# Edge-list setup: tile boundaries counted by matmul and spread across partitions, with an earlier signal that the GAT run maxima are ready

A Trainium2 kernel in raw Bass, reviewed for correctness before it was run.

## The reference

~~~python
import numpy as np
import jax
import jax.numpy as jnp
def _softmax(x, axis=-1):
    return jax.nn.softmax(x, axis=axis)
def _gelu(x):
    return jax.nn.gelu(x, approximate=True)
def _silu(x):
    return jax.nn.silu(x)
def _sigmoid(x):
    return jax.nn.sigmoid(x)
def _layernorm(x, axis=-1, eps=1e-05):
    m = jnp.mean(x, axis=axis, keepdims=True)
    v = jnp.var(x, axis=axis, keepdims=True)
    return (x - m) / jnp.sqrt(v + eps)
def _scatter_add(tgt, idx, src, axis=0):
    return tgt.at[idx].add(src)
def _segment_sum(src, seg, n):
    return jax.ops.segment_sum(src, seg, n)
kernel_name = 'mk_gnn_resnorm_d4_gnn_r32_555e2f'
def setup_inputs(seed: int=0):
    np.random.seed(seed)
    _w = jnp.asarray
    def _rec_inputs():
        import jax
        import jax.numpy as jnp
        _gk = jax.random.key(seed)
        x = -0.000202 + 1 * jax.random.normal(jax.random.fold_in(_gk, 1), (3125, 64), jnp.float32)
        src = jax.random.randint(jax.random.fold_in(_gk, 2), (50000,), 0, 3125, jnp.int32)
        dst = jnp.minimum((3125 * jax.random.uniform(jax.random.fold_in(_gk, 3), (50000,)) ** 2.0).astype(jnp.int32), 99999)
        _o = jnp.argsort(dst, stable=True)
        src = src[_o]
        dst = dst[_o]
        edge_type_65 = jax.random.randint(jax.random.fold_in(_gk, 13), (50000,), 0, 65, jnp.int32)
        edge_weight = jax.random.uniform(jax.random.fold_in(_gk, 14), (50000,), jnp.float32, 0.0, 1)
        return (x, src, dst, edge_type_65, edge_weight)
    x, src, dst, edge_type_65, edge_weight = _rec_inputs()
    def _L0_gnn_setup():
        import jax, jax.numpy as jnp
        import numpy as np
        N = 3125
        E = 50000
        F_IN = 64
        H = 8
        C = 8
        NEG_SLOPE = 0.2
        def gat_layer(x, src, dst, W, a_src, a_dst, b):
            h = (x @ W).reshape(N, H, C)
            alpha_s = jnp.einsum('nhc,hc->nh', h, a_src)
            alpha_d = jnp.einsum('nhc,hc->nh', h, a_dst)
            e = jax.nn.leaky_relu(alpha_s[src] + alpha_d[dst], NEG_SLOPE)
            m = jax.ops.segment_max(e, dst, num_segments=N)
            ex = jnp.exp(e - m[dst])
            denom = jax.ops.segment_sum(ex, dst, num_segments=N)
            alpha = ex / (denom[dst] + 1e-16)
            out = jax.ops.segment_sum(h[src] * alpha[:, :, None], dst, num_segments=N)
            return out.reshape(N, H * C) + b
        key = jax.random.key(seed)
        ks = jax.random.split(key, 14)
        x = jax.random.normal(ks[0], (N, F_IN), dtype=jnp.float32)
        edge_index = jax.random.randint(ks[1], (2, E), 0, N, dtype=jnp.int64)
        inp = {'x': x, 'edge_index': edge_index}
        s = 1.0 / np.sqrt(F_IN)
        for li, kbase in zip((1, 2, 3), (2, 6, 10)):
            inp[f'W{li}'] = jax.random.uniform(ks[kbase], (F_IN, H * C), jnp.float32, -s, s)
            inp[f'a_src{li}'] = jax.random.uniform(ks[kbase + 1], (H, C), jnp.float32, -s, s)
            inp[f'a_dst{li}'] = jax.random.uniform(ks[kbase + 2], (H, C), jnp.float32, -s, s)
            inp[f'b{li}'] = jnp.zeros((H * C,), jnp.float32)
        return inp
    _L0_gnn_all = _L0_gnn_setup()
    _L0_gnn_in = {k: v for k, v in _L0_gnn_all.items() if k in ('W1', 'a_src1', 'a_dst1', 'b1', 'W2', 'a_src2', 'a_dst2', 'b2', 'W3', 'a_src3', 'a_dst3', 'b3')}
    del _L0_gnn_all
    def _L1_gnn_setup():
        import jax, jax.numpy as jnp
        import numpy as np
        N, E, D, R, L = (50000, 18750, 64, 65, 2)
        def _rgcn_conv(x, src, dst, edge_type, W_r, W_root, b):
            n, d = x.shape
            r = W_r.shape[0]
            seg = dst * r + edge_type
            msg = x[src]
            agg = jax.ops.segment_sum(msg, seg, num_segments=n * r).reshape(n, r, d)
            cnt = jax.ops.segment_sum(jnp.ones((msg.shape[0],), x.dtype), seg, num_segments=n * r).reshape(n, r, 1)
            mean = agg / jnp.maximum(cnt, 1.0)
            out = jnp.einsum('nrd,rdk->nk', mean, W_r)
            return out + x @ W_root + b
        key = jax.random.key(seed)
        ks = jax.random.split(key, 10)
        x = jax.random.normal(ks[0], (N, D), dtype=jnp.float32)
        edge_index = jax.random.randint(ks[1], (2, E), 0, N, dtype=jnp.int64)
        edge_type = jax.random.randint(ks[2], (E,), 0, R, dtype=jnp.int64)
        s = 1.0 / np.sqrt(D)
        W = jax.random.normal(ks[3], (L, R, D, D), dtype=jnp.float32) * s
        root = jax.random.normal(ks[4], (L, D, D), dtype=jnp.float32) * s
        bias = jax.random.normal(ks[5], (L, D), dtype=jnp.float32) * 0.01
        res_W = jax.random.normal(ks[6], (L, D, D), dtype=jnp.float32) * s
        res_b = jax.random.normal(ks[7], (L, D), dtype=jnp.float32) * 0.01
        return {'x': x, 'edge_index': edge_index, 'edge_type': edge_type, 'W': W, 'root': root, 'bias': bias, 'res_W': res_W, 'res_b': res_b}
    _L1_gnn_all = _L1_gnn_setup()
    _L1_gnn_in = {k: v for k, v in _L1_gnn_all.items() if k in ('W', 'root', 'bias', 'res_W', 'res_b')}
    del _L1_gnn_all
    def _L2_gnn_setup():
        import jax, jax.numpy as jnp
        import numpy as np
        N_NODES = 3125
        N_EDGES = 37500
        D_FEAT = 64
        key = jax.random.key(seed)
        k1, k2, k3 = jax.random.split(key, 3)
        feat = jax.random.normal(k1, (N_NODES, D_FEAT), dtype=jnp.float32)
        eps = jnp.zeros((1,), dtype=jnp.float32)
        edge_src = jax.random.randint(k2, (N_EDGES,), 0, N_NODES, dtype=jnp.int32)
        edge_dst = jax.random.randint(k3, (N_EDGES,), 0, N_NODES, dtype=jnp.int32)
        return {'feat': feat, 'eps': eps, 'edge_src': edge_src, 'edge_dst': edge_dst}
    _L2_gnn_all = _L2_gnn_setup()
    _L2_gnn_in = {k: v for k, v in _L2_gnn_all.items() if k in ('eps',)}
    del _L2_gnn_all
    def _L3_gnn_setup():
        import jax, jax.numpy as jnp
        import numpy as np
        N_NODES = 3125
        N_EDGES = 50000
        D = 64
        BN_EPS = 1e-05
        def _bn(x, gamma, beta):
            mu = jnp.mean(x, axis=0)
            var = jnp.var(x, axis=0)
            return gamma * (x - mu) * jax.lax.rsqrt(var + BN_EPS) + beta
        key = jax.random.key(seed)
        ks = jax.random.split(key, 8)
        h = jax.random.normal(ks[0], (N_NODES, D), dtype=jnp.float32)
        edge_weight = jax.random.uniform(ks[1], (N_EDGES,), dtype=jnp.float32)
        src = jax.random.randint(ks[2], (N_EDGES,), 0, N_NODES)
        dst = jax.random.randint(ks[3], (N_EDGES,), 0, N_NODES)
        W1 = jax.random.normal(ks[4], (D, D), dtype=jnp.float32) * (1.0 / np.sqrt(D))
        W2 = jax.random.normal(ks[5], (D, D), dtype=jnp.float32) * (1.0 / np.sqrt(D))
        return {'h': h, 'edge_weight': edge_weight, 'src': src, 'dst': dst, 'W1': W1, 'b1': jnp.zeros((D,), jnp.float32), 'gamma1': jnp.ones((D,), jnp.float32), 'beta1': jnp.zeros((D,), jnp.float32), 'W2': W2, 'b2': jnp.zeros((D,), jnp.float32), 'gamma2': jnp.ones((D,), jnp.float32), 'beta2': jnp.zeros((D,), jnp.float32)}
    _L3_gnn_all = _L3_gnn_setup()
    _L3_gnn_in = {k: v for k, v in _L3_gnn_all.items() if k in ('W1', 'b1', 'gamma1', 'beta1', 'W2', 'b2', 'gamma2', 'beta2')}
    del _L3_gnn_all
    return {'x': x, 'src': src, 'dst': dst, 'edge_type_65': edge_type_65, 'edge_weight': edge_weight, 'L0_gnn_W1': _L0_gnn_in['W1'], 'L0_gnn_a_src1': _L0_gnn_in['a_src1'], 'L0_gnn_a_dst1': _L0_gnn_in['a_dst1'], 'L0_gnn_b1': _L0_gnn_in['b1'], 'L0_gnn_W2': _L0_gnn_in['W2'], 'L0_gnn_a_src2': _L0_gnn_in['a_src2'], 'L0_gnn_a_dst2': _L0_gnn_in['a_dst2'], 'L0_gnn_b2': _L0_gnn_in['b2'], 'L0_gnn_W3': _L0_gnn_in['W3'], 'L0_gnn_a_src3': _L0_gnn_in['a_src3'], 'L0_gnn_a_dst3': _L0_gnn_in['a_dst3'], 'L0_gnn_b3': _L0_gnn_in['b3'], 'L1_gnn_W': _L1_gnn_in['W'], 'L1_gnn_root': _L1_gnn_in['root'], 'L1_gnn_bias': _L1_gnn_in['bias'], 'L1_gnn_res_W': _L1_gnn_in['res_W'], 'L1_gnn_res_b': _L1_gnn_in['res_b'], 'L2_gnn_eps': _L2_gnn_in['eps'], 'L3_gnn_W1': _L3_gnn_in['W1'], 'L3_gnn_b1': _L3_gnn_in['b1'], 'L3_gnn_gamma1': _L3_gnn_in['gamma1'], 'L3_gnn_beta1': _L3_gnn_in['beta1'], 'L3_gnn_W2': _L3_gnn_in['W2'], 'L3_gnn_b2': _L3_gnn_in['b2'], 'L3_gnn_gamma2': _L3_gnn_in['gamma2'], 'L3_gnn_beta2': _L3_gnn_in['beta2']}
def reference(x, src, dst, edge_type_65, edge_weight, L0_gnn_W1, L0_gnn_a_src1, L0_gnn_a_dst1, L0_gnn_b1, L0_gnn_W2, L0_gnn_a_src2, L0_gnn_a_dst2, L0_gnn_b2, L0_gnn_W3, L0_gnn_a_src3, L0_gnn_a_dst3, L0_gnn_b3, L1_gnn_W, L1_gnn_root, L1_gnn_bias, L1_gnn_res_W, L1_gnn_res_b, L2_gnn_eps, L3_gnn_W1, L3_gnn_b1, L3_gnn_gamma1, L3_gnn_beta1, L3_gnn_W2, L3_gnn_b2, L3_gnn_gamma2, L3_gnn_beta2):
    import jax
    import jax.numpy as jnp
    def _L0_gnn_ref(x, edge_index, W1, a_src1, a_dst1, b1, W2, a_src2, a_dst2, b2, W3, a_src3, a_dst3, b3):
        import jax, jax.numpy as jnp
        import numpy as np
        N = 3125
        E = 50000
        F_IN = 64
        H = 8
        C = 8
        NEG_SLOPE = 0.2
        def gat_layer(x, src, dst, W, a_src, a_dst, b):
            h = (x @ W).reshape(N, H, C)
            alpha_s = jnp.einsum('nhc,hc->nh', h, a_src)
            alpha_d = jnp.einsum('nhc,hc->nh', h, a_dst)
            e = jax.nn.leaky_relu(alpha_s[src] + alpha_d[dst], NEG_SLOPE)
            m = jax.ops.segment_max(e, dst, num_segments=N)
            ex = jnp.exp(e - m[dst])
            denom = jax.ops.segment_sum(ex, dst, num_segments=N)
            alpha = ex / (denom[dst] + 1e-16)
            out = jax.ops.segment_sum(h[src] * alpha[:, :, None], dst, num_segments=N)
            return out.reshape(N, H * C) + b
        loop = jnp.arange(N, dtype=edge_index.dtype)
        src = jnp.concatenate([edge_index[0], loop])
        dst = jnp.concatenate([edge_index[1], loop])
        h = jax.nn.relu(gat_layer(x, src, dst, W1, a_src1, a_dst1, b1))
        h = jax.nn.relu(gat_layer(h, src, dst, W2, a_src2, a_dst2, b2))
        return gat_layer(h, src, dst, W3, a_src3, a_dst3, b3)
    def _L1_gnn_ref(x, edge_index, edge_type, W, root, bias, res_W, res_b):
        import jax, jax.numpy as jnp
        import numpy as np
        N, E, D, R, L = (50000, 18750, 64, 65, 2)
        def _rgcn_conv(x, src, dst, edge_type, W_r, W_root, b):
            n, d = x.shape
            r = W_r.shape[0]
            seg = dst * r + edge_type
            msg = x[src]
            agg = jax.ops.segment_sum(msg, seg, num_segments=n * r).reshape(n, r, d)
            cnt = jax.ops.segment_sum(jnp.ones((msg.shape[0],), x.dtype), seg, num_segments=n * r).reshape(n, r, 1)
            mean = agg / jnp.maximum(cnt, 1.0)
            out = jnp.einsum('nrd,rdk->nk', mean, W_r)
            return out + x @ W_root + b
        src, dst = (edge_index[0], edge_index[1])
        h = x
        for l in range(W.shape[0]):
            conv = _rgcn_conv(h, src, dst, edge_type, W[l], root[l], bias[l])
            conv = jax.nn.relu(conv)
            res = jax.nn.relu(h @ res_W[l] + res_b[l])
            h = conv + res
        return h
    def _L2_gnn_ref(feat, eps, edge_src, edge_dst):
        import jax, jax.numpy as jnp
        import numpy as np
        N_NODES = 3125
        N_EDGES = 37500
        D_FEAT = 64
        messages = feat[edge_src]
        neigh = jax.ops.segment_sum(messages, edge_dst, num_segments=N_NODES)
        return (1.0 + eps) * feat + neigh
    def _L3_gnn_ref(h, edge_weight, src, dst, W1, b1, gamma1, beta1, W2, b2, gamma2, beta2):
        import jax, jax.numpy as jnp
        import numpy as np
        N_NODES = 3125
        N_EDGES = 50000
        D = 64
        BN_EPS = 1e-05
        def _bn(x, gamma, beta):
            mu = jnp.mean(x, axis=0)
            var = jnp.var(x, axis=0)
            return gamma * (x - mu) * jax.lax.rsqrt(var + BN_EPS) + beta
        msg = h[src] * edge_weight[:, None]
        agg = jax.ops.segment_sum(msg, dst, num_segments=h.shape[0])
        x = agg + h
        x = jax.nn.relu(_bn(x @ W1 + b1, gamma1, beta1))
        x = jax.nn.relu(_bn(x @ W2 + b2, gamma2, beta2))
        return x
    edge_index = jnp.stack([src, dst])
    x = _layernorm(x + _L0_gnn_ref(x, edge_index, L0_gnn_W1, L0_gnn_a_src1, L0_gnn_a_dst1, L0_gnn_b1, L0_gnn_W2, L0_gnn_a_src2, L0_gnn_a_dst2, L0_gnn_b2, L0_gnn_W3, L0_gnn_a_src3, L0_gnn_a_dst3, L0_gnn_b3), axis=-1)
    x = _layernorm(x + _L1_gnn_ref(x, edge_index, edge_type_65, L1_gnn_W, L1_gnn_root, L1_gnn_bias, L1_gnn_res_W, L1_gnn_res_b), axis=-1)
    x = _layernorm(x + _L2_gnn_ref(x, L2_gnn_eps, src, dst), axis=-1)
    x = _layernorm(x + _L3_gnn_ref(x, edge_weight, src, dst, L3_gnn_W1, L3_gnn_b1, L3_gnn_gamma1, L3_gnn_beta1, L3_gnn_W2, L3_gnn_b2, L3_gnn_gamma2, L3_gnn_beta2), axis=-1)
    return x
_drawn_inputs = setup_inputs
def setup_inputs(seed=0):
    import zlib
    import numpy as np
    out = dict(_drawn_inputs(seed))
    spreads = {'L0_gnn_b1': (0.0, 0.585),
     'L0_gnn_b2': (0.0, 0.1),
     'L0_gnn_b3': (0.0, 0.1),
     'L3_gnn_b1': (0.0, 2.0),
     'L3_gnn_gamma1': (1.0, 0.2),
     'L3_gnn_beta1': (0.0, 0.1),
     'L3_gnn_b2': (0.0, 2.0),
     'L3_gnn_gamma2': (1.0, 0.2),
     'L3_gnn_beta2': (0.0, 0.1)}
    factors = {'L0_gnn_W1': 8.0,
     'L0_gnn_a_src1': 8.0,
     'L0_gnn_a_dst1': 23.539,
     'L0_gnn_a_src2': 8.0,
     'L0_gnn_a_dst2': 8.0,
     'L0_gnn_a_src3': 8.0,
     'L0_gnn_a_dst3': 28.843,
     'L1_gnn_bias': 8.0,
     'L1_gnn_res_b': 8.0}
    for name, (base, spread) in spreads.items():
        noise = np.random.default_rng([zlib.crc32(name.encode()), seed]).standard_normal(out[name].shape)
        drawn = base * np.exp(spread * noise) if base else spread * noise
        out[name] = jnp.asarray(drawn.astype(out[name].dtype))
    for name, factor in factors.items():
        out[name] = (out[name] * factor).astype(out[name].dtype)
    return out
~~~

## The kernel before

This version passed the check below.

Parts that the change does not touch are left out, as marked.

~~~python
from contextlib import ExitStack, contextmanager
import concourse.bass as bass
from concourse import mybir
F32 = mybir.dt.float32
I32 = mybir.dt.int32
BF16 = mybir.dt.bfloat16
ALU = mybir.AluOpType
ACT = mybir.ActivationFunctionType
X = mybir.AxisListType.X
P = 128
NODES, D = 3125, 64
EDGES = 50000
HEADS, C = 8, 8
REL = 65
TILES = -(-NODES // P)
LAST = NODES - (TILES - 1) * P
CHUNKS = -(-EDGES // P)
EB = -(-CHUNKS // P)
STEPS = CHUNKS + TILES
HALF = 8
ITERS = STEPS // (2 * HALF)
RUN = 2 * HALF
SL = STEPS * P // RUN
PITCH, PERBANK = 84, 6
BANKS = -(-TILES // PERBANK)
CW = REL + 2
PIECES = 16
WIDE = CW * D // PIECES
GROUPS = [(t, min(4, TILES - t)) for t in range(0, TILES, 4)]
NEVER = 4000.0
BIG = 1.0e30
EPS = 1e-5
# ... lines 33 to 56 left out
        base = self.total
        self.loop_at = (reg, first, per, base)
        yield
        assert self.total == base + per, (self.total - base, per)
        self.total = base + (last - first) * per
        self.loop_at = None
def build(nc, a, out):
    with ExitStack() as ctx:
        def sb(name, shape, dt=F32):
            return ctx.enter_context(nc.sbuf_tensor(name, shape, dt))
        def sem(name):
            return ctx.enter_context(nc.semaphore(name))
        def dram(name, shape, dt=F32):
            return nc.dram_tensor(name, shape, dt).ap()
        arena = sb("arena", [P, 2 * REL * D + 3 * CW * D // 2])
        raw = arena[:, 0:4 * EB * P].bitcast(I32).rearrange("p (q b e) -> p q b e", q=4, b=EB)
        lists = arena[:, 4 * EB * P:8 * EB * P].rearrange("p (q b e) -> p q b e", q=4, b=EB)
        pick = arena[:, 8 * EB * P:8 * EB * P + EB * STEPS].rearrange("p (b s) -> p b s", b=EB)
        both_T = arena[:, 0:2 * SL].rearrange("p (i a e) -> p i a e", a=2, e=P)
        smax = arena[:, 2 * SL:3 * SL].rearrange("p (i e) -> p i e", e=P)
        key_s = arena[:, 0:SL].rearrange("p (s h) -> p s h", h=HEADS)
        key_T = arena[:, 3 * SL:4 * SL].rearrange("p (i e) -> p i e", e=P)
        flags = arena[:, 2 * SL:3 * SL].rearrange("p (i e) -> p i e", e=P)
        stage = arena[:, 0:2 * REL * D].rearrange("p (s c) -> p s c", s=2)
        w_full = arena[:, 0:CW * D]
        w_halves = slice(0, CW * D // 2), slice(CW * D // 2, CW * D)
        w_part = [arena[:, 2 * REL * D + n * CW * D // 2:2 * REL * D + (n + 1) * CW * D // 2].bitcast(BF16)
                  for n in range(3)]
        ring = sb("ring", [P, 2, HALF, D + HEADS])
        onehot = sb("onehot", [P, 2, HALF, P])
        onehot_h = onehot[:].rearrange("p a s n -> p (a s n)").bitcast(BF16).rearrange(
            "p (q n k) -> p q n k", q=4, k=HALF)
        onehot_T = sb("onehot_T", [P, 2, HALF, P], BF16)
        msg = sb("msg", [P, 2, HALF, D + 2 * HEADS])
        relhot = sb("relhot", [P, 2, REL, HALF], BF16)
        relsel = msg[:].rearrange("p a s c -> p (a s c)")[:, 0:2 * HALF * REL].rearrange("p (a s c) -> p a s c", a=2, c=REL)
        gz = sb("gz", [P, 2, HALF, HEADS])
        idx_now = sb("idx_now", [P, 2, HALF], I32)
# ... lines 95 to 104 left out
        msg4 = work[:, 0:4 * HALF * (D + 2 * HEADS)].rearrange("p (q s c) -> p q s c", q=4, s=HALF)
        msg3 = arena[:, 3 * SL:3 * SL + 6 * HALF * (D + 2 * HEADS)].bitcast(BF16).rearrange(
            "p (q m s c) -> p q m s c", q=4, m=3, s=HALF)
        first_end, last_end, ahead, behind, carry_f, carry_b = (
            work[0:HEADS, n * STEPS:(n + 1) * STEPS] for n in range(6))
        small = sb("small", [P, 6, TILES * HEADS])
        iota = sb("iota", [P, P])
        ident = sb("ident", [P, P])
        ident_h = sb("ident_h", [P, P], BF16)
        ones = sb("ones", [P, P])
        iota_k = sb("iota_k", [P, P, HALF], BF16)
        iota_rel = sb("iota_rel", [P, REL, HALF], BF16)
        iota_s = onehot[:].rearrange("p a s n -> p (a s n)")[:, 0:STEPS]
        part = sb("part", [P, 1])
        zero = sb("zero", [1, P])
        node_of = sb("node_of", [P, STEPS])
        key = msg[:].rearrange("p a s c -> p (a s c)")[:, EB * P:EB * P + STEPS]
        rel_of = sb("rel_of", [P, STEPS], BF16)
        node_h = sb("node_h", [P, STEPS], BF16)
        weight = sb("weight", [P, STEPS])
        count = sb("count", [P, STEPS])
        inv_degree = sb("inv_degree", [P, TILES])
        tile_of = sb("tile_of", [P, STEPS])
        tmp_s, tmp_s2 = (onehot[:].rearrange("p a s n -> p (a s n)")[:, n * STEPS:(n + 1) * STEPS]
                         for n in (1, 2))
        src_idx = sb("src_idx", [P, STEPS], I32)
        rel_idx = sb("rel_idx", [P, STEPS], I32)
        place = sb("place", [1, STEPS], I32)
        ends = sb("ends", [P, TILES - 1])
        joins = sb("joins", [P, SL + 1], BF16)
        joins_back = sb("joins_back", [P, ITERS, P], BF16)
        in_first = sb("in_first", [P, SL], BF16)
        in_last = sb("in_last", [P, SL], BF16)
        goes_on, pass_f, pass_b = (sb(n, [HEADS, STEPS]) for n in ("goes_on", "pass_f", "pass_b"))
        shift = sb("shift", [HEADS, 2 * P - HEADS])
        run_max = sb("run_max", [P, 2, P])
        logits_now = sb("logits_now", [P, 2, P])
        weights_now = sb("weights_now", [P, 2, P])
        carries = sb("carries", [P, 2, ITERS])
        cols = sb("cols", [P, 1])
        wn = sb("wn", [D, D])
        vecs = sb("vecs", [P, 4, D])
        eps1 = sb("eps1", [P, 1])
        xT = sb("xT", [D, 2, 4, P])
        x3s = sb("x3s", [P, 3 * D], BF16)
        x3T = sb("x3T", [P, 2, 2, P], BF16)
        st = sb("st", [P, 8, D])
        ps = ctx.enter_context(nc.psum_tensor("ps", [P, 8, 512], F32))
# ... lines 153 to 164 left out
        def of_bank(m, b, col, n):
            k = min(PERBANK, TILES - b * PERBANK)
            v = m[:, b * 512:b * 512 + k * PITCH].rearrange("p (t c) -> p t c", c=PITCH)
            return v[:, :, col:col + n], slice(b * PERBANK, b * PERBANK + k)
        HV = 2 * ITERS
# ... lines 170 to 174 left out
        class Round:
            def __init__(self, n, name, kind, layer=0):
# ... lines 177 to 185 left out
                if kind == "gat":
# ... lines 187 to 195 left out
                    self.to_heads_out = signal("to_heads_out", ITERS * m)
                    self.scanned = signal("scanned", m)
                    self.ends_T = signal("ends_T", m)
                    self.carried = signal("carried", m)
# ... lines 200 to 215 left out
                    signal("proj_" + k, len(GROUPS) * n) for k in ("turned", "xT", "made", "out"))
        gats = [(Projection(l, f"gat{l}_w"), Round(l, f"gat{l}", "gat", l)) for l in range(3)]
        bns = [Projection(3 + l, f"bn{l}_w") for l in range(2)]
        def bank_of(slot, n):
            return (n + 2 * slot) % 7
        class Expansion:
            def __init__(self, l):
                self.w = signal(f"rel{l}_w")
                self.vec = signal(f"rel{l}_vec")
                self.inp = signal("exp_in", l)
                self.xs, self.tr, self.xT = (signal("exp_" + k, TILES * l) for k in ("xs", "turned", "xT"))
                self.mm = signal("exp_made", 9 * TILES * l)
                self.out_v = signal("exp_out_v", 6 * TILES * l)
                self.out_a = signal("exp_out_a", 4 * TILES * l)
        rels = [(Expansion(l), Round(3 + l, f"rel{l}", "rel", l)) for l in range(2)]
        gin, wgin = Round(5, "gin", "sum"), Round(6, "wgin", "weighted")
        w_cast, w_rest = sem("w_cast"), sem("w_rest")
        loaded, lists_loaded, pads_set = sem("loaded"), sem("lists_loaded"), sem("pads_set")
        const_ready, ends_counted, ends_summed = sem("const_ready"), sem("ends_counted"), sem("ends_summed")
        ones_ready = sem("ones_ready")
        picks_ready, picked, edge_lists_ready = sem("picks_ready"), sem("picked"), sem("edge_lists_ready")
        keys_ready, keys_T, keys_out = sem("keys_ready"), sem("keys_T"), sem("keys_out")
        key_ends = sem("key_ends")
        bn_part, bn_total, bn_done = sem("bn_part"), sem("bn_total"), sem("bn_done")
        var_ready, std_ready = sem("var_ready"), sem("std_ready")
        x_final, out_written = sem("x_final"), sem("out_written")
        v_own = sem("v_own")
        gather_begun, tile_begun = sem("gather_begun"), sem("tile_begun")
        block = ctx.enter_context(nc.Block())
        def every(v, n=D):
            return v.rearrange("(a n) -> a n", a=1).broadcast_to([P, n])
        def halves(eng, body, last=ITERS):
            body(0, 0, True)
            body(0, 1, True)
            with eng.Fori(1, last) as i:
                body(i, 0, False)
                body(i, 1, False)
        def halves_by_four(eng, body, before=None, last=HV // 4):
            for b in range(4):
                body(b // 2, b % 2, b, b, True)
            with eng.Fori(1, last) as j:
                with (before(j) if before else ExitStack()):
                    for b in range(4):
                        body(j * 2 + b // 2, b % 2, j * 4 + b, b, False)
        def tiles_by_two(eng, body):
            body(0, 0, True)
            body(1, 1, True)
            with eng.Fori(1, TILES // 2) as i:
                body(i * 2, 0, False)
                body(i * 2 + 1, 1, False)
            body(TILES - 1, 0, False, True)
        @block.sync
        def _(sp):
# ... lines 269 to 272 left out
            sp.dma_start(eps1[:], every(a["L2_gnn_eps"], 1)).then_inc(loaded, 16)
            full, rest = (EB - 1) * P * P, EDGES // P - (EB - 1) * P
            for q, n in enumerate(("dst", "src", "edge_type_65", "edge_weight")):
                o = raw[:, q] if q < 3 else lists[:, 3]
                sp.dma_start(o[:, 0:EB - 1, :],
                             a[n][0:full].rearrange("(b p e) -> p b e", p=P, e=P)).then_inc(lists_loaded, 16)
                sp.dma_start(o[0:rest, EB - 1, :],
                             a[n][full:full + rest * P].rearrange("(p e) -> p e", e=P)).then_inc(lists_loaded, 16)
                sp.dma_start(o[rest:rest + 1, EB - 1, 0:EDGES % P],
                             a[n][full + rest * P:].rearrange("(a e) -> a e", a=1)).then_inc(lists_loaded, 16)
            for pj, r in gats:
# ... lines 284 to 348 left out
        def _(pool):
            ok = dict(allow_small_or_imprecise_dtypes=True)
            pool.iota(iota[:], pattern=[[1, P]], base=0, channel_multiplier=0, **ok).then_inc(const_ready, 1)
            pool.iota(iota_k[:], pattern=[[1, P], [0, HALF]], base=0, channel_multiplier=0, **ok).then_inc(const_ready, 1)
            pool.iota(iota_rel[:], pattern=[[1, REL], [0, HALF]], base=0, channel_multiplier=0, **ok).then_inc(const_ready, 1)
            pool.iota(shift[:], pattern=[[1, 2 * P - HEADS]], base=HEADS - P, channel_multiplier=-1, **ok).then_inc(const_ready, 1)
            pool.iota(iota_s, pattern=[[1, STEPS]], base=0, channel_multiplier=0, **ok).then_inc(const_ready, 1)
            pool.iota(part[:], pattern=[[0, 1]], base=0, channel_multiplier=1, **ok).then_inc(const_ready, 1)
            def gather(r, table, width):
                if r.kind == "rel":
# ... lines 359 to 362 left out
                def body(i, q, peeled):
                    r.staged.wait(pool, i * 2 + (q + 1))
                    pool.sem_inc(gather_begun, 1)
                    for k in range(HALF):
                        pool.indirect_dma_start(
# ... lines 368 to 398 left out
        def _(act):
# ... lines 400 to 419 left out
            for pj, r in gats:
# ... lines 421 to 423 left out
                if r.layer == 0:
                    stage_half(r, 1, 1)
                    for g in range(0, ITERS, 4):
                        n = min(4, ITERS - g)
                        act.wait_ge(keys_T, g // 4 + 1)
                        act.copy(key_T[:, g:g + n, :], ps[:, 5 + g // 4 % 2, 0:n * P].rearrange("p (i e) -> p i e", e=P))\
                           .then_inc(keys_out, 1)
                def body(i, q, peeled, ahead=True):
                    if ahead:
                        if not (peeled and q == 0):
# ... lines 434 to 440 left out
                def heads_out(i):
                    r.to_heads.wait(act, i + 1)
                    act.copy(both_T[:, bass.ds(i, 1)].squeeze(1), both_ps).then_inc(r.to_heads_out.sem, 1)
                body(0, 0, True, ahead=r.layer > 0)
                body(0, 1, True)
                with act.Fori(1, ITERS - 1) as i:
                    body(i, 0, False)
# ... lines 448 to 483 left out
                for b in range(4):
                    parts(ITERS - 2 + b // 2, b % 2, HV - 4 + b, b, False, True)
                mids(HV - 1, 3)
            rels[0][0].w.wait(act, 16 * 6)
# ... lines 488 to 504 left out
            for ex, r in rels:
# ... lines 506 to 513 left out
                def body(t, slot, peeled, last=False):
# ... lines 515 to 518 left out
                    for n in (1, 3, 5, 7):
                        ex.mm.wait(act, t * 9 + (n + 1))
                        act.copy(stage[:, slot, n * 512:(n + 1) * 512], ps[:, bank_of(slot, n), :]).then_inc(ex.out_a.sem, 1)
                        if n == 3 and not last:
                            turned_out(t + 1, 1 - slot)
                parts_out(0, True)
                turned_out(0, 0)
                tiles_by_two(act, body)
# ... lines 527 to 536 left out
        def _(pe):
            def project(pj, src):
# ... lines 539 to 548 left out
                for g, (t, n) in enumerate(GROUPS):
                    if g + 1 < len(GROUPS):
                        turn(g + 1)
                    pj.xT.wait(pe, g + 1)
                    if g >= 2:
                        pj.out.wait(pe, g - 1)
                    for k in range(n):
                        ins = pe.matmul(ps[:, (7, 4)[g % 2], k * D:(k + 1) * D], xT[:, g % 2, k, :], wn[:], start=True, stop=True)
                    ins.then_inc(pj.mm.sem, 1)
            def clear_sums():
                for b in range(BANKS):
                    pe.matmul(ps[:, b, :], zero[:], zero[:].unsqueeze(1).broadcast_to([1, 4, P]), start=True, stop=False, skip_group_check=True)
            def places(i, q):
                return nc.values_load_multi_w_load_instructions(
                    place[0:1, bass.ds(i * (2 * HALF) + q * HALF, HALF)], engines=(mybir.EngineType.PE,),
                    min_val=0, max_val=(BANKS - 1) * 512 + (PERBANK - 1) * PITCH,
                    skip_runtime_bounds_check_because="a step's tile is a count of TILES - 1 comparisons, "
                                                      "so its place is one of the TILES places")[1]
            pe.wait_ge(ones_ready, 1)
            pe.wait_ge(ends_counted, 1)
            pe.matmul(ps[:, 7, 0:TILES - 1], ones[:], ends[:], start=True, stop=True).then_inc(ends_summed, 1)
            pe.wait_ge(picks_ready, 1)
            for q in range(4):
                for b in range(EB):
                    ins = pe.matmul(ps[:, q, 0:STEPS], lists[:, q, b, :], pick[:, b, :],
                                    start=b == 0, stop=b == EB - 1)
            ins.then_inc(picked, 1)
            def by_head(bank, m):
                for j in range(RUN):
                    ins = pe.matmul(ps[0:HEADS, bank, j:STEPS:RUN], ident[:, j * HEADS:(j + 1) * HEADS], m,
                                    start=True, stop=True, skip_group_check=True)
                return ins
            def by_pair(bank, m):
                for j in range(RUN):
                    at = (RUN - 1 - j) * HEADS
                    ins = pe.matmul(ps[:, bank, 0:ITERS], shift[:, at:at + P], m[:, j:STEPS:RUN],
                                    start=j == 0, stop=j == RUN - 1)
                return ins
            for pj, r in gats:
# ... lines 588 to 602 left out
                def look(i, q, peeled):
# ... lines 604 to 610 left out
                    if r.layer == 0:
                        for k in range(HALF):
                            pe.matmul(flat[:, bass.ds(at[k], REL)], onehot_h[:, q, :, k], relhot[:, q, :, k],
                                      start=False, stop=False, skip_group_check=True)
                    if r.layer != 1 and not (peeled and q == 0):
                        r.taken.wait(pe, i * 2 + q)
# ... lines 617 to 619 left out
                    for k in range(HALF):
# ... lines 621 to 624 left out
                        for m in range(3):
                            ins = pe.matmul(o[:, 0:n], onehot_T[:, q, k, :], nodeq[:, m, bass.ds(at[k], n)],
                                            start=m == 0, stop=m == 2, skip_group_check=True)
                    ins.then_inc(r.looked.sem, 1)
                def turn_logits(i):
# ... lines 630 to 634 left out
                    ins.then_inc(r.to_heads.sem, 1)
                look(0, 0, True)
                look(0, 1, True)
                with pe.Fori(1, ITERS) as i:
                    look(i, 0, False)
                    turn_logits(i - 1)
                    look(i, 1, False)
                turn_logits(ITERS - 1)
                r.scanned.wait(pe, 1)
                by_head(5, smax[:, :, 0])
                by_head(6, smax[:, :, P - 1]).then_inc(r.ends_T.sem, 1)
# ... lines 646 to 657 left out
                def add(i, q, b, slot, peeled, last=False):
# ... lines 659 to 662 left out
                    for k in range(HALF):
                        for m in range(3):
                            ins = pe.matmul(flat[:, bass.ds(at[k], D + 2 * HEADS)], onehot_h[:, slot, :, k],
                                            msg3[:, slot, m, k, :], start=False, stop=False, skip_group_check=True)
                    ins.then_inc(r.summed.sem, 1)
                turn_weights(0)
                turn_weights(1)
                halves_by_four(pe, add, last=HV // 4 - 1)
                for b in range(4):
                    add(ITERS - 2 + b // 2, b % 2, HV - 4 + b, b, False, True)
            def add_gathered(r, before):
                before.acc_read.wait(pe, 1)
                clear_sums()
                def add(i, q, peeled):
# ... lines 677 to 679 left out
                    for k in range(HALF):
                        ins = pe.matmul(flat[:, bass.ds(at[k], D)], onehot[:, q, k, :], ring[:, q, k, 0:D],
                                        start=False, stop=False, skip_group_check=True)
                    ins.then_inc(r.summed.sem, 1)
                halves(pe, add)
            for ex, r in rels:
# ... lines 686 to 691 left out
                def next_tile(t):
                    ex.xs.wait(pe, t + 1)
                    pe.sem_inc(tile_begun, 1)
                    pe.transpose(x3_ps[:, 0, :], x3s[:, 0:2 * D], ident_h[:])
                    pe.transpose(x3_ps[:, 1, :], x3s[:, D:3 * D], ident_h[:]).then_inc(ex.tr.sem, 1)
                next_tile(0)
                def body(t, slot, peeled, last=False):
                    zeroth = isinstance(t, int) and t == 0
                    ex.xT.wait(pe, t + 1)
                    for n in range(9):
# ... lines 702 to 705 left out
                        if n >= 7 or not zeroth:
                            if k % 2:
                                ex.out_a.wait(pe, t * 4 + (k // 2 + 1 - 4 * o))
                            else:
                                ex.out_v.wait(pe, t * 6 + (6 * (k == 8) or k // 2 + 1) - 6 * o)
                        m = min(512, CW * D - n * 512)
                        for k, turned in ((0, 0), (1, 0), (2, 1)):
                            ins = pe.matmul(ps[:, bank_of(slot, n), 0:m], x3T[:, slot, turned, :], w_part[k][:, n * 512:n * 512 + m],
# ... lines 714 to 723 left out
            for l, pj in enumerate(bns):
                project(pj, y)
                for n in range(2):
                    pe.wait_ge(bn_part, 2 * l + n + 1)
                    pe.matmul(ps[:, 6, 256 + n * D:256 + (n + 1) * D], ones[:], st[:, 2 * n, :], start=True, stop=True)\
                      .then_inc(bn_total, 1)
        @block.vector
        def _(v):
            own_order = Order(v, v_own)
            then, done, wait = own_order.then, own_order.done, own_order.wait
            wide = [P, TILES, D]
            done(v.memset(x[:, TILES - 1, :], 0.0))
            done(v.memset(raw[:, 0], int(NEVER)))
            done(v.memset(raw[:, 1:3], 0))
            done(v.memset(lists[:, 3], 0.0))
            wait()
            v.memset(zero[:], 0.0).then_inc(pads_set, 1)
            done(v.memset(ones[:], 1.0))
            done(v.memset(tile_of[:], 0.0))
            done(v.memset(goes_on[:, 0:1], -BIG))
            done(v.memset(pass_b[:, STEPS - 1:STEPS], -BIG))
            done(v.memset(nodeq[:], 0.0))
            v.wait_ge(const_ready, 6)
            then(v.tensor_scalar(ident[:], iota[:], part[:, 0:1], None, ALU.is_equal))
            done(v.tensor_scalar(shift[:], shift[:], 0.0, None, ALU.is_equal))
            then(v.tensor_copy(ident_h[:], ident[:]))
            v.memset(ends[:], 0.0).then_inc(ones_ready, 1)
            v.wait_ge(lists_loaded, 16 * 12)
            done(v.tensor_copy(lists[:, 0:2], raw[:, 0:2]))
            then(v.scalar_tensor_tensor(lists[:, 2], raw[:, 1], float(REL), raw[:, 2], ALU.mult, ALU.add))
            dsts = lists[:, 0].rearrange("p b e -> p (b e)")
            below = msg[:].rearrange("p a b c -> p (a b c)")[:, 0:EB * P]
            for t in range(TILES - 1):
                then(v.tensor_scalar(below, dsts, float((t + 1) * P), None, ALU.is_lt))
                then(v.tensor_reduce(ends[:, t:t + 1], below, X, ALU.add))
            v.sem_inc(ends_counted, 1)
            v.wait_ge(ends_summed, 1)
            then(v.tensor_scalar(ends[:], ps[:, 7, 0:TILES - 1], 1.0 / P, CHUNKS - 0.5, ALU.mult, ALU.min))
            then(v.tensor_tensor(ends[:], ends[:], iota[:, 0:TILES - 1], ALU.add))
            for t in range(TILES - 1):
                then(v.scalar_tensor_tensor(tile_of[:], iota_s, ends[:, t:t + 1], tile_of[:], ALU.is_gt, ALU.add))
            then(v.tensor_scalar(tmp_s, tile_of[:], float(PITCH), None, ALU.mult))
            for b in range(1, BANKS):
                then(v.tensor_scalar(tmp_s2, tile_of[:], float(PERBANK * b), float(512 - PERBANK * PITCH),
                                     ALU.is_ge, ALU.mult))
                then(v.tensor_tensor(tmp_s, tmp_s, tmp_s2, ALU.add))
            then(v.tensor_copy(place[:], tmp_s[0:1, :]))
            then(v.tensor_tensor(tmp_s2, iota_s, tile_of[:], ALU.subtract))
            for b in range(EB):
                then(v.tensor_scalar(pick[:, b, :], tmp_s2, part[:, 0:1], float(b * P), ALU.subtract, ALU.is_equal))
            v.sem_inc(picks_ready, 1)
            v.wait_ge(picked, 1)
            dst_ps, src_ps, rel_ps, w_ps = (ps[:, q, 0:STEPS] for q in range(4))
            then(v.scalar_tensor_tensor(node_of[:], tile_of[:], -float(P), dst_ps, ALU.mult, ALU.add))
            then(v.tensor_scalar(tmp_s, node_of[:], 0.0, None, ALU.is_ge))
            then(v.scalar_tensor_tensor(tmp_s2, node_of[:], float(P), tmp_s, ALU.is_lt, ALU.mult))
            then(v.scalar_tensor_tensor(key, dst_ps, 1.0, tmp_s2, ALU.add, ALU.mult))
            then(v.tensor_copy(tmp_s, src_ps))
            done(v.scalar_tensor_tensor(rel_of[:], tmp_s, -float(REL), rel_ps, ALU.mult, ALU.add))
            done(v.tensor_copy(src_idx[:], src_ps))
            done(v.tensor_copy(rel_idx[:], rel_ps))
            done(v.tensor_copy(weight[:], w_ps))
            then(v.tensor_copy(key_s, key.unsqueeze(2).broadcast_to([P, STEPS, HEADS])))
            v.sem_inc(keys_ready, 1)
            then(v.tensor_scalar(tmp_s, node_of[:], 1.0, None, ALU.add))
            then(v.tensor_tensor(tmp_s, tmp_s, tmp_s2, ALU.mult))
            then(v.tensor_scalar(node_h[:], tmp_s, -1.0, None, ALU.add))
            v.sem_inc(edge_lists_ready, 1)
            wait()
            def segments():
# ... lines 794 to 807 left out
                then(v.tensor_scalar(single, single, -BIG, None, ALU.mult))
                done(v.tensor_tensor(pass_f[:], goes_on[:], single, ALU.min))
                then(v.tensor_tensor(pass_b[:, 0:STEPS - 1], goes_on[:, 1:], single[:, 0:STEPS - 1], ALU.min))
            def one_hots(at, q, scale=None):
                for k in range(HALF):
                    c = lambda m: m[:, bass.ds(at + k, 1)]
                    if scale is None:
                        ins = v.tensor_scalar(onehot[:, q, k, :], iota[:], c(node_of), None, ALU.is_equal)
                    else:
                        ins = v.tensor_scalar(onehot[:, q, k, :], iota[:], c(node_of), c(scale),
                                              ALU.is_equal, ALU.mult)
                return ins
            def one_hots_h(at, slot):
                return v.tensor_tensor(onehot_h[:, slot], iota_k[:],
                                       node_h[:, bass.ds(at, HALF)].unsqueeze(1).broadcast_to([P, P, HALF]), ALU.is_equal)
            def project(pj, dst, bias=None):
                pj.w.wait(v, 64)
# ... lines 825 to 856 left out
            def read_sums(r, dst, n):
# ... lines 858 to 861 left out
                wait()
                v.sem_inc(r.acc_read.sem, 1)
            v.wait_ge(loaded, 48)
            h_of, as_of = ht[:, :, 0:D], ht[:, :, D:D + HEADS]
            sm = [small[:, k, :].rearrange("p (t h) -> p t h", h=HEADS) for k in range(6)]
            for pj, r in gats:
                v.sem_inc(pj.inp.sem, 1)
                project(pj, h_of)
                for k, o in ((0, as_of), (1, sm[0])):
# ... lines 871 to 876 left out
                in_parts(w1[:, :, 0:2 * HEADS], 0)
                v.sem_inc(r.table_ready.sem, 1)
                if r.layer == 0:
                    segments()
                def mark(half, q, free):
# ... lines 882 to 885 left out
                    if r.layer < 2:
                        done(ins)
                        ins = v.tensor_tensor(relhot[:, q], iota_rel[:],
                                              rel_of[:, bass.ds(at, HALF)].unsqueeze(1).broadcast_to([P, REL, HALF]),
                                              ALU.is_equal)
                    ins.then_inc(r.hot.sem, 1)
                def take(i, q):
# ... lines 893 to 897 left out
                    if r.layer == 1:
                        pieces = [(k, min(PERBANK, HALF - k), ps[:, 2 * q + k // PERBANK, 0:PERBANK * PITCH]
                                   .rearrange("p (s c) -> p s c", c=PITCH)) for k in range(0, HALF, PERBANK)]
                    else:
# ... lines 902 to 927 left out
                    m = both_T[:, bass.ds(i, 1)].squeeze(1)
                    then(v.tensor_tensor(run_max[:, 0], m[:, 0], m[:, 1], ALU.max))
                    then(v.tensor_tensor_scan(run_max[:, 1, ::-1], joins_back[:, bass.ds(i, 1)].squeeze(1), run_max[:, 0, ::-1],
                                              -BIG, ALU.add, ALU.max))
                    then(v.tensor_tensor_scan(smax[:, bass.ds(i, 1)].squeeze(1), joins[:, bass.ds(i * P, P)], run_max[:, 1],
                                              -BIG, ALU.add, ALU.max))
                per_half = {0: 3, 1: 1 + 4 * 2 + 1, 2: 2}[r.layer]
                mark(0, 0, None)
                mark(1, 1, None)
                take(0, 0)
                with v.Fori(1, ITERS) as i, own_order.loop(i, 1, ITERS, 2 * per_half + (5 if r.layer == 0 else 3)):
                    mark(i * 2, 0, i * 2 - 1)
                    take(i - 1, 1)
                    mark(i * 2 + 1, 1, i * 2)
                    take(i, 0)
                    scan(i - 1)
                take(ITERS - 1, 1)
                scan(ITERS - 1)
                wait()
                if r.layer == 0:
                    for b in range(BANKS):
                        m, ts = of_bank(flat, b, 0, REL)
                        done(v.tensor_copy(u[:, ts, 0:REL], m))
                    wait()
                    then(v.tensor_reduce(inv_degree[:], u[:, :, 0:REL], X, ALU.add))
                    then(v.tensor_scalar(inv_degree[:], inv_degree[:], 1.0, None, ALU.max))
                    then(v.reciprocal(inv_degree[:], inv_degree[:]))
                    in_parts(u[:, :, 0:REL], 2 * HEADS)
                if r.layer == 1:
                    then(v.tensor_scalar(count[:], count[:], 1.0, None, ALU.max))
                    then(v.reciprocal(count[:], count[:]))
                v.sem_inc(r.acc_clear.sem, 1)
                v.sem_inc(r.scanned.sem, 1)
                r.ends_T.wait(v, 1)
                done(v.tensor_copy(first_end, ps[0:HEADS, 5, 0:STEPS]))
                done(v.tensor_copy(last_end, ps[0:HEADS, 6, 0:STEPS]))
                done(v.memset(carry_f[:, 0:1], -BIG))
                then(v.memset(carry_b[:, STEPS - 1:STEPS], -BIG))
                done(v.tensor_tensor_scan(ahead, pass_f[:], last_end, -BIG, ALU.add, ALU.max))
                then(v.tensor_tensor_scan(behind[:, ::-1], pass_b[:, ::-1], first_end[:, ::-1], -BIG, ALU.add, ALU.max))
                done(v.tensor_tensor(carry_f[:, 1:], ahead[:, 0:STEPS - 1], goes_on[:, 1:], ALU.add))
                then(v.tensor_tensor(carry_b[:, 0:STEPS - 1], behind[:, 1:], goes_on[:, 1:], ALU.add))
                v.sem_inc(r.carried.sem, 1)
                r.carries_T.wait(v, 1)
                then(v.tensor_copy(carries[:], ps[:, 5:7, 0:ITERS]))
                def maxima(i):
                    m = smax[:, bass.ds(i, 1)].squeeze(1)
                    for n, block in enumerate((in_first, in_last)):
                        ins = v.scalar_tensor_tensor(m, block[:, bass.ds(i * P, P)], carries[:, n, bass.ds(i, 1)], m,
                                                     ALU.add, ALU.max)
                        if n == 0:
# ... lines 979 to 1005 left out
                for b in range(4):
                    weigh(ITERS - 2 + b // 2, b % 2, HV - 4 + b, b, False, True)
                low(HV - 3, 1)
                low(HV - 2, 2)
# ... lines 1010 to 1014 left out
                then(v.tensor_tensor(sm[0], ex, exs, ALU.add))
                then(v.tensor_scalar(sm[1], sm[0], 0.5, None, ALU.is_lt))
                then(v.tensor_tensor(sm[2], exs, sm[1], ALU.add))
                then(v.tensor_tensor(sm[3], ex, sm[2], ALU.add))
# ... lines 1019 to 1025 left out
                if r.layer < 2:
                    then(v.tensor_scalar(y[:], y[:], 0.0, None, ALU.max))
                v.sem_inc(r.finished.sem, 1)
            then(v.tensor_tensor(w1, x[:], y[:], ALU.add))
            layernorm(1)
# ... lines 1031 to 1054 left out
            for ex_, r in rels:
# ... lines 1056 to 1059 left out
                then(v.tensor_tensor(low, w1, mid, ALU.subtract))
                v.sem_inc(ex_.inp.sem, 1)
                def body(t, slot, peeled, last=False):
                    if not peeled:
# ... lines 1064 to 1079 left out
                then(v.scalar_tensor_tensor(y[:], w1, 0.0, w2, ALU.max, ALU.add))
                v.sem_inc(r.finished.sem, 1)
            then(v.tensor_tensor(w1, x[:], y[:], ALU.add))
            layernorm(2)
            v.sem_inc(gin.table_ready.sem, 1)
            sum_round(gin, None)
            then(v.tensor_scalar(small[:, 0, 0:1], eps1[:, 0:1], 1.0, None, ALU.add))
            then(v.scalar_tensor_tensor(w2, x[:], small[:, 0, 0:1], u[:, :, 0:D], ALU.mult, ALU.add))
            then(v.tensor_tensor(w1, x[:], w2, ALU.add))
            layernorm(3)
            v.sem_inc(wgin.table_ready.sem, 1)
            sum_round(wgin, weight)
            then(v.tensor_tensor(y[:], u[:, :, 0:D], x[:], ALU.add))
            then(v.tensor_scalar(cols[:, 0:1], part[:, 0:1], float(LAST), None, ALU.is_lt))
            for l, pj in enumerate(bns):
                v.sem_inc(pj.inp.sem, 1)
                project(pj, w1, vecs[:, 0, :])
                every_tile = lambda m: m.unsqueeze(1).broadcast_to(wide)
# ... lines 1098 to 1121 left out
_INS = (["x", "src", "dst", "edge_type_65", "edge_weight"]
# ... lines 1123 to 1125 left out
def kernel(**inputs):
# ... lines 1127 to 1132 left out
    for name in _INS:
        v = _np.ascontiguousarray(inputs[name])
        arrays[f"in_{name}"] = v
        args[name] = nc.dram_tensor(f"in_{name}", v.shape, _mybir.dt.from_np(v.dtype), kind="ExternalInput").ap()
    out = nc.dram_tensor("out_0", (NODES, D), F32, kind="ExternalOutput").ap()
# ... lines 1138 to 1141 left out
~~~

## The change

The setup phase must know, for each step, which node tile it belongs to. The 24 "destination below this boundary" masks now go to a bf16 area of the arena, and TensorE sums each one into its own PSUM row by sliding a one-hot column. The vector engine then needs one reduction, one comparison and one copy in place of two chains of 24 dependent steps, with a ones matmul adding the 24 comparisons per step. In the GAT rounds, `scanned` is signalled right after the last scan, so the transposes of the run ends overlap the vector engine's remaining work on the counts.

~~~diff
--- before.py
+++ after.py
@@ -71,8 +71,10 @@
         arena = sb("arena", [P, 2 * REL * D + 3 * CW * D // 2])
         raw = arena[:, 0:4 * EB * P].bitcast(I32).rearrange("p (q b e) -> p q b e", q=4, b=EB)
         lists = arena[:, 4 * EB * P:8 * EB * P].rearrange("p (q b e) -> p q b e", q=4, b=EB)
         pick = arena[:, 8 * EB * P:8 * EB * P + EB * STEPS].rearrange("p (b s) -> p b s", b=EB)
+        below = arena[:, 8 * EB * P + EB * STEPS:8 * EB * P + EB * STEPS + (TILES - 1) * EB * P // 2].bitcast(BF16).rearrange(
+            "p (t n) -> p t n", t=TILES - 1)
         both_T = arena[:, 0:2 * SL].rearrange("p (i a e) -> p i a e", a=2, e=P)
         smax = arena[:, 2 * SL:3 * SL].rearrange("p (i e) -> p i e", e=P)
         key_s = arena[:, 0:SL].rearrange("p (s h) -> p s h", h=HEADS)
         key_T = arena[:, 3 * SL:4 * SL].rearrange("p (i e) -> p i e", e=P)
@@ -129,9 +131,10 @@
                          for n in (1, 2))
         src_idx = sb("src_idx", [P, STEPS], I32)
         rel_idx = sb("rel_idx", [P, STEPS], I32)
         place = sb("place", [1, STEPS], I32)
-        ends = sb("ends", [P, TILES - 1])
+        ends = sb("ends", [TILES - 1, 1])
+        a_column = sb("a_column", [P, 2 * TILES - 1], BF16)
         joins = sb("joins", [P, SL + 1], BF16)
         joins_back = sb("joins_back", [P, ITERS, P], BF16)
         in_first = sb("in_first", [P, SL], BF16)
         in_last = sb("in_last", [P, SL], BF16)
@@ -230,9 +233,10 @@
         rels = [(Expansion(l), Round(3 + l, f"rel{l}", "rel", l)) for l in range(2)]
         gin, wgin = Round(5, "gin", "sum"), Round(6, "wgin", "weighted")
         w_cast, w_rest = sem("w_cast"), sem("w_rest")
         loaded, lists_loaded, pads_set = sem("loaded"), sem("lists_loaded"), sem("pads_set")
-        const_ready, ends_counted, ends_summed = sem("const_ready"), sem("ends_counted"), sem("ends_summed")
+        const_ready, below_ready, ends_summed = sem("const_ready"), sem("below_ready"), sem("ends_summed")
+        passed_ready, tiles_counted = sem("passed_ready"), sem("tiles_counted")
         ones_ready = sem("ones_ready")
         picks_ready, picked, edge_lists_ready = sem("picks_ready"), sem("picked"), sem("edge_lists_ready")
         keys_ready, keys_T, keys_out = sem("keys_ready"), sem("keys_T"), sem("keys_out")
         key_ends = sem("key_ends")
@@ -564,10 +568,16 @@
                     min_val=0, max_val=(BANKS - 1) * 512 + (PERBANK - 1) * PITCH,
                     skip_runtime_bounds_check_because="a step's tile is a count of TILES - 1 comparisons, "
                                                       "so its place is one of the TILES places")[1]
             pe.wait_ge(ones_ready, 1)
-            pe.wait_ge(ends_counted, 1)
-            pe.matmul(ps[:, 7, 0:TILES - 1], ones[:], ends[:], start=True, stop=True).then_inc(ends_summed, 1)
+            for t in range(TILES - 1):
+                pe.wait_ge(below_ready, t + 1)
+                ins = pe.matmul(ps[0:TILES - 1, 7, 0:EB * P], a_column[:, TILES - 1 - t:2 * TILES - 2 - t], below[:, t, :],
+                                start=t == 0, stop=t == TILES - 2)
+            ins.then_inc(ends_summed, 1)
+            pe.wait_ge(passed_ready, 1)
+            pe.matmul(ps[:, 7, 0:STEPS], ones[0:TILES - 1, :], tmp_s[0:TILES - 1, :], start=True, stop=True)\
+              .then_inc(tiles_counted, 1)
             pe.wait_ge(picks_ready, 1)
             for q in range(4):
                 for b in range(EB):
                     ins = pe.matmul(ps[:, q, 0:STEPS], lists[:, q, b, :], pick[:, b, :],
@@ -738,31 +748,30 @@
             done(v.memset(lists[:, 3], 0.0))
             wait()
             v.memset(zero[:], 0.0).then_inc(pads_set, 1)
             done(v.memset(ones[:], 1.0))
-            done(v.memset(tile_of[:], 0.0))
             done(v.memset(goes_on[:, 0:1], -BIG))
             done(v.memset(pass_b[:, STEPS - 1:STEPS], -BIG))
             done(v.memset(nodeq[:], 0.0))
             v.wait_ge(const_ready, 6)
             then(v.tensor_scalar(ident[:], iota[:], part[:, 0:1], None, ALU.is_equal))
             done(v.tensor_scalar(shift[:], shift[:], 0.0, None, ALU.is_equal))
             then(v.tensor_copy(ident_h[:], ident[:]))
-            v.memset(ends[:], 0.0).then_inc(ones_ready, 1)
+            v.tensor_scalar(a_column[:], iota[:, 0:2 * TILES - 1], float(TILES - 1), None, ALU.is_equal).then_inc(ones_ready, 1)
             v.wait_ge(lists_loaded, 16 * 12)
             done(v.tensor_copy(lists[:, 0:2], raw[:, 0:2]))
             then(v.scalar_tensor_tensor(lists[:, 2], raw[:, 1], float(REL), raw[:, 2], ALU.mult, ALU.add))
             dsts = lists[:, 0].rearrange("p b e -> p (b e)")
-            below = msg[:].rearrange("p a b c -> p (a b c)")[:, 0:EB * P]
             for t in range(TILES - 1):
-                then(v.tensor_scalar(below, dsts, float((t + 1) * P), None, ALU.is_lt))
-                then(v.tensor_reduce(ends[:, t:t + 1], below, X, ALU.add))
-            v.sem_inc(ends_counted, 1)
+                v.tensor_scalar(below[:, t, :], dsts, float((t + 1) * P), None, ALU.is_lt).then_inc(below_ready, 1)
             v.wait_ge(ends_summed, 1)
-            then(v.tensor_scalar(ends[:], ps[:, 7, 0:TILES - 1], 1.0 / P, CHUNKS - 0.5, ALU.mult, ALU.min))
-            then(v.tensor_tensor(ends[:], ends[:], iota[:, 0:TILES - 1], ALU.add))
-            for t in range(TILES - 1):
-                then(v.scalar_tensor_tensor(tile_of[:], iota_s, ends[:, t:t + 1], tile_of[:], ALU.is_gt, ALU.add))
+            then(v.tensor_reduce(ends[:], ps[0:TILES - 1, 7, 0:EB * P], X, ALU.add))
+            then(v.tensor_scalar(ends[:], ends[:], 1.0 / P, CHUNKS - 0.5, ALU.mult, ALU.min))
+            then(v.tensor_tensor(ends[:], ends[:], part[0:TILES - 1, :], ALU.add))
+            then(v.tensor_scalar(tmp_s[0:TILES - 1, :], iota_s[0:TILES - 1, :], ends[:, 0:1], None, ALU.is_gt))
+            v.sem_inc(passed_ready, 1)
+            v.wait_ge(tiles_counted, 1)
+            then(v.tensor_copy(tile_of[:], ps[:, 7, 0:STEPS]))
             then(v.tensor_scalar(tmp_s, tile_of[:], float(PITCH), None, ALU.mult))
             for b in range(1, BANKS):
                 then(v.tensor_scalar(tmp_s2, tile_of[:], float(PERBANK * b), float(512 - PERBANK * PITCH),
                                      ALU.is_ge, ALU.mult))
@@ -942,8 +951,9 @@
                     take(i, 0)
                     scan(i - 1)
                 take(ITERS - 1, 1)
                 scan(ITERS - 1)
+                v.sem_inc(r.scanned.sem, 1)
                 wait()
                 if r.layer == 0:
                     for b in range(BANKS):
                         m, ts = of_bank(flat, b, 0, REL)
@@ -956,9 +966,8 @@
                 if r.layer == 1:
                     then(v.tensor_scalar(count[:], count[:], 1.0, None, ALU.max))
                     then(v.reciprocal(count[:], count[:]))
                 v.sem_inc(r.acc_clear.sem, 1)
-                v.sem_inc(r.scanned.sem, 1)
                 r.ends_T.wait(v, 1)
                 done(v.tensor_copy(first_end, ps[0:HEADS, 5, 0:STEPS]))
                 done(v.tensor_copy(last_end, ps[0:HEADS, 6, 0:STEPS]))
                 done(v.memset(carry_f[:, 0:1], -BIG))
~~~

## The check

The check is the build for the chip, then a run in the instruction-level simulator with its race detector on. The run must end, and the outputs must be finite and agree with the reference within bounds. The ways it can end:

A. it passes
B. a data race: two accesses to the same memory (SBUF, PSUM or DRAM) that nothing orders, a PSUM bank conflict among them
C. a semaphore race: a wait that different increments can meet, or an increment or clear that is not ordered with a wait and can change what the wait sees
D. deadlock or hang: instructions wait on each other for ever, whether the build finds the cycle, the simulator stops, or the run times out
E. NaN or inf turns up in an output or on the way
F. wrong values: finite, but they differ from the reference by more than the check allows
G. a read of memory that was never written or still holds another tile's data, or an access out of bounds
H. the build refuses the kernel: no space, an operand or instruction that the hardware rules do not allow, or a check of the builder such as low-precision accumulation
I. the chip stops the program with an error

## The review, before the run

**Arena space for `below`.** With EB=4, STEPS=416 and TILES=25, `pick` ends at 4096+1664=5760. `below` takes 24*512/2=6144 fp32 columns, 5760 to 11904, inside the arena's 14752. It does not touch `raw`, `lists` or `pick`, of which `lists` is live at the same time. It overlaps `both_T`, `smax`/`flags` and `key_T`. ACT writes `key_T` only after `act.wait_ge(keys_T, ...)`, which PE raises after all 24 mask matmuls. DVE rewrites `flags` and `smax` long after `v.wait_ge(ends_summed, 1)`.

**Mask handoff.** Each DVE write covers its own `below[:, t, :]` and increments `below_ready` once, 24 in all. PE waits for `t + 1`. All increments come from one in-order engine, so each count names one instruction. The writes are outside `v_own`, but DVE's later wait on `ends_summed` covers them. `dsts` is settled by the `then` before the loop.

**Sliding column.** `a_column` is 49 wide with its one at column 24. The slice `[24-t : 48-t]` holds that one at index t, for t=0 (24:48) through t=23 (1:25). Row t of the output is therefore the partition sum of mask t. The instruction that writes `a_column` raises `ones_ready`, after waits that also cover `ones`.

**Bank 7.** The first group is [24, 512] fp32, exactly one bank. Its start is at t=0, its stop at t=23, and no other matmul falls between. DVE reads after `ends_summed`. The second matmul, [128, 416], follows `passed_ready`, which is sent after DVE has waited for its reduction. DVE's copy to `tile_of` follows `tiles_counted`. The first projection into bank 7 comes after `picks_ready` in PE order.

**`tmp_s`.** DVE writes rows 0:24 and PE reads exactly rows 0:24 with `ones[0:TILES - 1, :]`. The next full write of `tmp_s` follows `tiles_counted`. The copy writes all of `tile_of`, so dropping its memset leaves no unwritten bytes.

**Numerics.** Masks are 0/1 in bf16, sums are at most 50000 in fp32, and 1/128 is a power of two. The padding value 4000 exceeds the largest boundary, 3072. `part[0:24]` adds t, as the iota row did before. The sum of `is_gt` over 24 partitions equals the old running count.

**Deadlock.** The chain is `ones_ready`, `below_ready`, `ends_summed`, `passed_ready`, `tiles_counted`, `picks_ready`, alternating DVE and PE with no cycle.

**Moved `scanned`.** This deserves the least trust, because PE now runs beside the DVE tail. `scan` ends with `then(v.tensor_tensor_scan(smax...))`, so `smax` has landed and the following `wait()` adds nothing. PE's `by_head` reads `smax` and `ident` and writes banks 5 and 6. The layer 0 tail reads PSUM through `of_bank(flat, b, 0, REL)` for b=0..4, so banks 0 to 4 only. The tail cannot overwrite `smax`, because `maxima` still needs it afterwards.

Earlier users of banks 5 and 6 are closed by the last scan. Its input `both_T` comes from ACT's final copy, which follows PE's transpose of what the last `take` produced. Clearing banks 0 to 4 has its own signal, `acc_clear`. DVE sends that before it waits on `ends_T`, and `carried` comes later still. The count stays at one per layer, and the next layer cannot run ahead because DVE waits on `ends_T`.

**Build.** `ends` shrinks from 96 to 4 bytes per partition and `a_column` adds 98. There are two more semaphores. The allocation looks fairly full by estimate, so a little doubt about space remains. Operands start at partition 0, and odd bf16 offsets are element-aligned. The Trainium skill's PSUM page requires an output of at most one bank and a first matmul that clears the written bits; both hold.

Chances: A 92%, B 3%, C 1%, D 1%, E 0.5%, F 1%, G 0.5%, H 1%, I 0%.
Forecast: A

## The result

The version passed the check.

## Which parts matter

Each of these was run through the same check:

- the change without its part at lines 742 to 750 (from `done(v.memset(tile_of[:], 0.0))`) of the kernel before: read memory that it had not written, or went out of bounds ("RuntimeError: Attempt to read data for sbuf tensor a_column (id: 39) accessed memory that's uninitialized")

## Why

The version passed with the race detector on, so the detector reported no unordered access in that run. The lines below show what carries each risky place.

**The 24 masks in flight.** DVE writes the masks with no own-engine wait between them. That is safe because each goes to its own slot, `below[:, t, :]`, and PE waits `pe.wait_ge(below_ready, t + 1)`. The increment sits on the producing instruction, so it fires on completion. Had one buffer been kept for all t, as the old `below` in `msg` was, DVE would have overwritten mask t while PE might still be reading it (not run).

**Where `below` lives.** It takes arena columns 5760 to 11904. `pick` ends at 5760, and `raw` and `lists` lie lower. A start at `8 * EB * P` alone would have put the masks under `pick`, which DVE writes after `ends_summed`. The masks would have been consumed by then, so even that would not clearly fail. An overlap with `lists[:, 0]` would have overwritten `dsts`, which every mask reads (not run).

**The sliding column.** The one is at index 24, and the slice starting at `TILES - 1 - t` brings it to index t. Every matmul writes all 24 rows, with zeros in the other 23. The flag `start=t == 0` keeps this right: `start=True` on each matmul would have overwritten the earlier rows with zeros (not run).

The left-out run decides one point. Without the part at lines 742 to 750, the simulator stopped on an uninitialised read of `a_column`. The `tensor_scalar` in that part is therefore the write PE depends on, and `ones_ready` on that instruction orders it. The same part drops the memset of `tile_of`, so that run says nothing about the memset. It is safe to drop because `then(v.tensor_copy(tile_of[:], ps[:, 7, 0:STEPS]))` writes the whole tensor before its first read.

**Short dependent chain on `ends`.** The tile is now `[24, 1]` and serves as a per-partition scalar in `ends[:, 0:1]`. Each step is wrapped in `then`. The Trainium skill's VectorE page reports that a `[P, 1]` statistic from `tensor_reduce`, used as the next instruction's scalar operand with no semaphore between, is read stale. Losing the `then` on the `tensor_tensor` that last writes `ends` would risk the same (not run).

**Bank 7 used twice.** The [24, 512] group takes all 512 columns of the bank on 24 partitions, and the [128, 416] product reuses it. `passed_ready` is sent after the reduction out of the bank, and `tiles_counted` guards the read back. Sending `passed_ready` before the reduction would have let PE overwrite the counts (not run).

**The earlier `scanned`.** Once it is sent, PE runs `by_head(5, ...)` and `by_head(6, ...)` beside the DVE tail. The last scan ends in `then(v.tensor_tensor_scan(smax...))`, so the maxima have landed. The layer 0 tail reads `of_bank(flat, b, 0, REL)` for `BANKS` = 5, which is banks 0 to 4 if `flat` starts at bank 0, as `clear_sums` suggests. Clearing those banks has its own signal, `acc_clear`, which was not moved.

**Numerics.** The masks are 0 or 1, exact in bf16. The sums stay at or below 50000 in fp32, and the scale 1/128 is a power of two.

**Not settled.** The bodies of `Order`, `take`, `in_parts` and PE's wait on `acc_clear` are left out, wholly or in part, so their part is inferred from the clean run. No run isolates the moved `scanned`, and none shows time saved.

## On a chip

The pass does not show that `then` holds the next vector instruction back on silicon, which matters for the scalar operand `ends[:, 0:1]` and for the separate `v.sem_inc` on `passed_ready` and `scanned`, which rely on the `then` before them; the measured stale read on the Trainium skill's VectorE page is the reason to care, and the body of `Order` is left out. That the overlap gained by the masks and the earlier `scanned` saves time on a chip rests on nothing shown.

## The review in hindsight

The forecast was right. The deciding step was the treatment of the moved signal: it listed what PE now touches early (`smax`, `ident`, banks 5 and 6) against what the DVE tail touches (banks 0 to 4). It then noted that `acc_clear` still guards the clearing.

The slice arithmetic for `a_column` at t=0 and t=23, and the check that the `tile_of` copy covers the whole tensor, closed two places where an operand could have been read out of bounds or before it was written. The left-out run confirms that nothing else writes `a_column` before it is read.

There is one real flaw in the aliasing list: "It overlaps `both_T`, `smax`/`flags` and `key_T`." `below` runs to column 11904, so it also lies under `w_part` (from 8320), `msg3` (from 9984) and part of `stage` (0 to 8320). From their use, these belong to later phases and the run found no race, but the list should have named them.

## What to carry to other kernels

When a reused scratch buffer becomes one slot per iteration so that two engines can overlap, work out the slot range in columns and list every other view of the same memory, later phases included. When a memset is dropped, find the full write that replaces it; when a new operand replaces an old one, confirm that it is written and that its writer raises the semaphore its reader waits on; the run without that write, in which the old memset of `ends` still raised `ones_ready`, stopped on an uninitialised read. When a signal is moved earlier, list what the woken engine reads and writes against everything the signalling engine still does, bank by bank.
